# A change to a kernel

A Trainium2 kernel in raw Bass. Each change is traced through the code before it is run; then its result is given, and at the end why.

## The inputs

From the reference program:

~~~python
kernel_name = 'mk_seq_preln_d2_jaxref_r8_b31a83'
~~~

The reference program's inputs, by name, type and shape:

~~~text
L0_attn_x: float32 [16, 256, 128]
L0_attn_Wqkv: float32 [128, 384]
L0_attn_bqkv: float32 [384]
L0_attn_Wout: float32 [128, 128]
L0_attn_bout: float32 [128]
L0_ffn_wf: float32 [128, 128]
L0_ffn_uf: float32 [128, 128]
L0_ffn_bf: float32 [128]
L0_ffn_wi: float32 [128, 128]
L0_ffn_ui: float32 [128, 128]
L0_ffn_bi: float32 [128]
L0_ffn_wc: float32 [128, 128]
L0_ffn_uc: float32 [128, 128]
L0_ffn_bc: float32 [128]
L0_ffn_wo: float32 [128, 128]
L0_ffn_uo: float32 [128, 128]
L0_ffn_bo: float32 [128]
L0_ffn_in_c: float32 [128]
L1_attn_w_qkv: float32 [384, 128]
L1_attn_w_out: float32 [128, 128]
L1_ffn_Wr: float32 [128, 16]
L1_ffn_br: float32 [16]
L1_ffn_W1: float32 [16, 128, 256]
L1_ffn_b1: float32 [16, 256]
L1_ffn_W2: float32 [16, 256, 128]
L1_ffn_b2: float32 [16, 128]
~~~

## The kernel

This version passes the check below. Parts that the changes do not touch are left out, as marked.

~~~python
from contextlib import ExitStack
import concourse.bass as bass
from concourse import mybir
F32 = mybir.dt.float32
BF16 = mybir.dt.bfloat16
I32 = mybir.dt.int32
U32 = mybir.dt.uint32
ALU = mybir.AluOpType
ACT = mybir.ActivationFunctionType
AX = mybir.AxisListType
P = 128
B = 16
S = 256
D = 128
H = 16
HD = D // H
TT = S // P
EPS = 1e-5
NG = 4
SIDES = 2
SLOT = 16
WEIGHED_IN = {2: (0,), 3: (1,), 4: (2, 3), 6: (4,), 7: (5,)}
RING = 3
PARTS = 3
HALF = 2
ROWS = 64
MAX_ROW = ROWS - PARTS
PRODUCTS = 6
SCALE = HD ** -0.5
UNITS = 8
AHEAD = 5
DVE_BANK = (0, 1, 1, 1, 1, 0, 1, 1)
ROOT_STEPS = 6
IDLE_FOR_LAST = 5
IDLE_AT_END = 10
IDLE_IN_FILL = {-1: 14}
TWO_ONES = 1.0 + 0x3F80 / 2 ** 23
class Signal:
    def __init__(self, nc, ctx, name, per=1):
        self.sem = ctx.enter_context(nc.semaphore(name))
        self.per = per
    def at(self, b, part=None):
        value = b * self.per + (self.per if part is None else part)
        assert not isinstance(value, int) or value > 0
        return value
    def due(self, b, part=None):
        value = b * self.per + (self.per if part is None else part)
        return not isinstance(value, int) or value > 0
def steady(eng, t):
    eng.nop(nofuse=True)
def both_tokens(X, b):
    return X[:, bass.ds(2 * b, TT), :].rearrange("p i d -> p d i")
def root_begun(t, pool, var, root, mark, b):
    y, v = root[:, 0, :], root[:, 2, :]
    steady(pool, t)
    pool.tensor_scalar(v, var, 1.0 / D, EPS, ALU.mult, ALU.add).then_inc(mark.sem, 1)
    pool.wait_ge(mark.sem, mark.at(b, 1))
    pool.tensor_tensor(y, v, t["power"][:, 0:TT], ALU.pow).then_inc(mark.sem, 1)
def normalized_by_vector(dve, X, mv, root, dst, mark, norm, b):
    y, u, v = root[:, 0, :], root[:, 1, :], root[:, 2, :]
    dve.wait_ge(mark.sem, mark.at(b, 2))
    dve.tensor_tensor(u, y, y, ALU.mult).then_inc(mark.sem, 1)
    dve.wait_ge(mark.sem, mark.at(b, 3))
    dve.scalar_tensor_tensor(out=u, in0=u, scalar=-0.5, in1=v, op0=ALU.mult, op1=ALU.mult).then_inc(mark.sem, 1)
    dve.wait_ge(mark.sem, mark.at(b, 4))
    dve.scalar_tensor_tensor(out=y, in0=u, scalar=1.5, in1=y, op0=ALU.add, op1=ALU.mult).then_inc(mark.sem, 2)
    dve.wait_ge(mark.sem, mark.at(b))
    for i in range(TT):
        dve.tensor_scalar(dst[:, i, :], X[:, 2 * b + i, :], mv[:, i, 1:2], root[:, 0, i:i + 1], ALU.subtract, ALU.mult).then_inc(norm.sem, 1)
def inverse_root(t, pool, var, root, mark, b):
    y, u, v = root[:, 0, :], root[:, 1, :], root[:, 2, :]
    root_begun(t, pool, var, root, mark, b)
    pool.wait_ge(mark.sem, mark.at(b, 2))
    pool.tensor_tensor(u, y, y, ALU.mult).then_inc(mark.sem, 1)
    pool.wait_ge(mark.sem, mark.at(b, 3))
    pool.tensor_tensor(u, u, v, ALU.mult).then_inc(mark.sem, 1)
    pool.wait_ge(mark.sem, mark.at(b, 4))
    steady(pool, t)
    pool.tensor_scalar(u, u, -0.5, 1.5, ALU.mult, ALU.add).then_inc(mark.sem, 1)
    pool.wait_ge(mark.sem, mark.at(b, 5))
    pool.tensor_tensor(y, y, u, ALU.mult).then_inc(mark.sem, 1)
def identity(pool, t):
    pool.memset(t["power"][:, :], -0.5).then_inc(t["const_steps"].sem, 1)
    pool.memset(t["ident"][:, :], 0.0).then_inc(t["const_steps"].sem, 1)
    pool.wait_ge(t["const_steps"].sem, 2)
    pool.affine_select(out=t["ident"][:, :], in_=t["ident"][:, :], compare_op=ALU.not_equal, fill=1.0, base=0, pattern=[[-1, P]],
                       channel_multiplier=1).then_inc(t["consts"].sem, 1)
def constants(pool, t, w):
# ... lines 89 to 105 left out
    pool.affine_select(out=w["before"][:, :], in_=w["before"][:, :], compare_op=ALU.is_gt, fill=0.0, base=0,
                       pattern=[[1, P]], channel_multiplier=-1).then_inc(t["consts"].sem, 1)
    for step, (op, base, sign) in enumerate(((ALU.is_ge, 0, 1), (ALU.is_ge, HD - 1, -1))):
        m = w["kv_mask"][:, 0:D].rearrange("p (h d) -> p h d", d=HD)
        pool.affine_select(out=m, in_=m, compare_op=op, fill=0.0, base=base, pattern=[[-HD * sign, H], [0, HD]],
                           channel_multiplier=sign).then_inc(t["consts"].sem, 1)
        pool.affine_select(out=w["kv_mask"][:, D:D + H], in_=w["kv_mask"][:, D:D + H], compare_op=op, fill=0.0, base=base,
                           pattern=[[-HD * sign, H]], channel_multiplier=sign).then_inc(t["consts"].sem, 1)
        pool.wait_ge(t["consts"].sem, 5 + 2 * step)
def attention_and_recurrence(nc, ctx, t, out_dbg=None):
    def sb(name, shape, dt=F32):
        return ctx.enter_context(nc.sbuf_tensor(name, shape, dt))
    def sig(name, per=1):
        return Signal(nc, ctx, name, per)
    with ExitStack() as scope:
        def psum(name, cols=512):
            return scope.enter_context(nc.psum_tensor(name, [P, cols], F32))
        def tmp(name, shape, dt=F32):
            return scope.enter_context(nc.sbuf_tensor(name, shape, dt))
# ... lines 125 to 141 left out
        QS = [tmp(f"QS_{r}", [P, H // HALF, S], BF16) for r in range(RING)]
        KS = [tmp(f"KS_{r}", [P, H // HALF, S], BF16) for r in range(RING)]
        V = [tmp(f"V_{r}", [P, TT, H, 32]) for r in range(RING)]
# ... lines 145 to 149 left out
        OT = [tmp(f"OT_{r}", [P, SIDES, S]) for r in range(RING)]
# ... lines 151 to 162 left out
        scratch = [nc.dram_tensor(f"scratch_{r}", [2, PRODUCTS, HD, H * S], BF16).ap() for r in range(RING)]
        max_rows = nc.dram_tensor("max_rows", [PARTS, H, S], BF16).ap()
# ... lines 165 to 182 left out
        score_p, prob_s, pv_p = sig("score_p", 8), sig("prob_s", 8), sig("pv_p", 8)
        OT_s = sig("OT_s", SIDES)
        xb_s = sig("xb_s")
        OQ_p, rz_s, on_s = sig("OQ_p", 2), sig("rz_s", 2), sig("on_s", 2)
        onT_p, onT_s = sig("onT_p"), sig("onT_s")
        proj_p, x1_s = sig("proj_p"), sig("x1_s")
        stats_b, root_b, norm_b = sig("stats_b"), sig("root_b", ROOT_STEPS), sig("norm_b", 2)
        xn2T_p, xn2T_s, xn2T_k = sig("xn2T_p"), sig("xn2T_s"), sig("xn2T_k")
        gfi_p, gfi_s = sig("gfi_p"), sig("gfi_s", 2)
        gc_p, gc_s = sig("gc_p"), sig("gc_s")
        cell = sig("cell", 2)
        t["cell"] = cell
        LAST = B + 5
        PEEL = 6
        def pipeline(eng, iteration):
            rounds = (B - 2 - PEEL) // RING
            for n in range(-2, PEEL):
                iteration(n, n % RING)
            with eng.Fori(0, rounds, 1) as k:
                for c in range(RING):
                    iteration(k * RING + (PEEL + c), (PEEL + c) % RING)
            for n in range(PEEL + rounds * RING, LAST):
                iteration(n, n % RING)
        def active(n, lag):
            return not isinstance(n, int) or 0 <= n - lag < B
        def at(n, first):
            return isinstance(n, int) and n == first
        def load_bias(eng, dims):
            for d in dims:
                eng.dma_start(bqk[d * H:(d + 1) * H, :], t["bqk"].rearrange("(h v d) j -> d v h j", v=HALF, d=HD)[d]).then_inc(qk_w_in.sem, 16)
        def unit_of(n, r, s):
            lag = 1 if s < UNITS - AHEAD else 0
            return n - lag, (r - lag) % RING, (s + AHEAD) % UNITS, active(n, lag)
        last_gates = [p_misc, p_dve[1], p_out]
        block = scope.enter_context(nc.Block())
        @block.sync
        def _(sp):
            xv = t["x_dram"].rearrange("(b p i) d -> p b (i d)", p=P, i=TT)
            sp.dma_start(X[:, 0:2, :].rearrange("p (b i) d -> p b (i d)", i=TT), xv[:, 0:1, :]).then_inc(x_in[0].sem, 16)
            sp.dma_start(X[:, 2:4, :].rearrange("p (b i) d -> p b (i d)", i=TT), xv[:, 1:2, :]).then_inc(x_in[1].sem, 16)
            load_bias(sp, range(HD // 2, HD))
            sp.dma_start(bv[:, :], t["bv"].partition_broadcast(P)).then_inc(bv_in.sem, 16)
            sp.wait_ge(qk_w_in.sem, qk_w_in.at(0))
            sp.dma_start(X[:, 4:8, :].rearrange("p (b i) d -> p b (i d)", i=TT), xv[:, 2:4, :]).then_inc(x_in[2].sem, 16)
            def iteration(n, r):
                for step in range(5):
                    for dst, src in t["w2_loads"][2 * step:2 * step + 2] if at(n, step + 1) else []:
                        sp.dma_start(dst[tuple(slice(None) for _ in dst.shape)], src).then_inc(t["w2"]["loaded"].sem, 16)
                def write_parts(b, q, step, pieces):
                    sp.wait_ge(split.sem, split.at(b, step))
                    to = scratch[q].rearrange("j s d (h t) -> j (d h) s t", t=S)
                    for side, i, lo, hi in pieces:
                        source = part[:, 1, i:i + hi - lo, :] if side else part[:, 0, i:i + 1, :].broadcast_to([P, hi - lo, S])
                        sp.dma_start(to[side][:, lo:hi, :], source).then_inc(parts_out.sem, 16)
                if active(n, -1):
                    b, q = n + 1, (r + 1) % RING
                    if stack_in.due(b - 1):
                        sp.wait_ge(stack_in.sem, stack_in.at(b - 1))
                    write_parts(b, q, 1, ((1, 0, 5, 6), (0, 0, 0, 3)))
                if active(n, 1):
                    sp.wait_ge(maxT_s.sem, maxT_s.at(n - 1))
                    sp.dma_start(max_rows.rearrange("i h t -> (i h) t"), maxT[:, :]).then_inc(maxrow_out.sem, 16)
                if active(n, -1):
                    write_parts(n + 1, (r + 1) % RING, 3, ((1, 0, 3, 5), (0, 1, 3, 5)))
                    write_parts(n + 1, (r + 1) % RING, 4, ((1, 0, 0, 3), (0, 2, 5, 6)))
                if active(n, 1):
                    b, q = n - 1, (r - 1) % RING
                    sp.wait_ge(maxrow_out.sem, maxrow_out.at(b))
                    sp.wait_ge(stack_in.sem, stack_in.at(b))
                    for u in range(HALF):
                        row = u * ROWS + MAX_ROW
                        sp.dma_start(QS[q][row:row + PARTS, :, :], max_rows[:, u * H // HALF:(u + 1) * H // HALF, :]).then_inc(maxrow_in.sem, 16)
                if active(n, -1):
                    b, q = n + 1, (r + 1) % RING
                    sp.wait_ge(parts_out.sem, parts_out.at(b))
                    if isinstance(n, int) and b < RING:
                        sp.wait_ge(fill_set[q].sem, fill_set[q].at(0))
                    if score_p.due(b - RING):
                        sp.wait_ge(score_p.sem, score_p.at(b - RING))
                    for side, stack in ((1, KS[q]), (0, QS[q])):
                        rows = scratch[q][side].rearrange("s d c -> (s d) c")
                        for u in range(HALF):
                            sp.dma_start(stack[u * ROWS:u * ROWS + PRODUCTS * HD, :, :], rows[:, u * H // HALF * S:(u + 1) * H // HALF * S])\
                                .then_inc(stack_in.sem, 16)
                if at(n, 1):
                    sp.dma_start(X[:, 20:2 * B, :].rearrange("p (b i) d -> p b (i d)", i=TT), xv[:, 10:B, :]).then_inc(x_in[0].sem, 16)
                    sp.dma_start(gates_w[:, :, :], t["gates_w"]).then_inc(w_in.sem, 16)
                    sp.dma_start(gates_u[:, :, :], t["gates_u"]).then_inc(w_in.sem, 16)
                    sp.dma_start(gates_b[:, :], t["gates_b"]).then_inc(w_in.sem, 16)
                    sp.dma_start(c_start[:, :], t["in_c"]).then_inc(w_in.sem, 16)
                steady(sp, t)
            pipeline(sp, iteration)
        @block.gpsimd
        def _(pool):
            identity(pool, t)
            def setup():
                pool.memset(zeros[:, :], 0.0).then_inc(setup_done.sem, 1)
                pool.wait_ge(w_in.sem, w_in.at(0))
                pool.tensor_scalar(gates_uh[:, :, :], gates_u[:, :, :], 0.5, None, ALU.mult).then_inc(setup_done.sem, 1)
                pool.tensor_scalar(gates_bh[:, :], gates_b[:, :], 0.5, None, ALU.mult).then_inc(setup_done.sem, 1)
                pool.wait_ge(setup_done.sem, 3)
                pool.tensor_scalar(state[:, :], zeros[:, :], c_start[:, 0:1], 2.0, ALU.add, ALU.mult)\
                    .then_inc(setup_done.sem, 1)
            def layer_norm(b, mv, root, dst, rt, nm):
                wide = lambda m: m.rearrange("p (i o) -> p i o", o=1).broadcast_to([P, TT, D])
                pool.wait_ge(rt.sem, rt.at(b))
                steady(pool, t)
                pool.tensor_tensor(dst[:, :, :], X[:, bass.ds(2 * b, 2), :], wide(mv[:, :, 1]), ALU.subtract).then_inc(nm.sem, 1)
                pool.wait_ge(nm.sem, nm.at(b, 1))
                pool.tensor_tensor(dst[:, :, :], dst[:, :, :], wide(root[:, 0, :]), ALU.mult).then_inc(nm.sem, 1)
            def split_max(b, q):
                pool.wait_ge(max_s.sem, max_s.at(b))
# ... lines 295 to 307 left out
            def iteration(n, r):
                if active(n, 1):
                    split_max(n - 1, (r - 1) % RING)
                if active(n, -1) and not at(n, -1):
                    b, q = n + 1, (r + 1) % RING
                    pool.wait_ge(qk_s.sem, qk_s.at(b))
                    if parts_out.due(b - 1):
                        pool.wait_ge(parts_out.sem, parts_out.at(b - 1))
                    steady(pool, t)
                    pool.tensor_copy(part[:, :, 0, :], qk[q][:, :, :]).then_inc(split.sem, 1)
                    pool.wait_ge(split.sem, split.at(b, 1))
                    pool.tensor_tensor(rest[:, :, :], qk[q][:, :, :], part[:, :, 0, :], ALU.subtract).then_inc(split.sem, 1)
                    pool.wait_ge(split.sem, split.at(b, 2))
                    steady(pool, t)
                    pool.tensor_copy(part[:, :, 1, :], rest[:, :, :]).then_inc(split.sem, 1)
                    pool.wait_ge(split.sem, split.at(b, 3))
                    pool.tensor_tensor(part[:, :, 2, :], rest[:, :, :], part[:, :, 1, :], ALU.subtract).then_inc(split.sem, 1)
                if active(n, 4):
                    b = n - 4
                    pool.wait_ge(xn2T_s.sem, xn2T_s.at(b))
                    steady(pool, t)
                    pool.tensor_copy(XN2T[:, b, :], xn2T[:, :]).then_inc(xn2T_k.sem, 1)
                if active(n, -2):
                    b, q = n + 2, (r + 2) % RING
                    pool.wait_ge(stats_a.sem, stats_a.at(b))
                    (root_begun if at(b, 0) else inverse_root)(t, pool, mv1[q][:, :, 2], root1[q], root_a, b)
                    if xnT_p.due(b - RING):
                        pool.wait_ge(xnT_p.sem, xnT_p.at(b - RING))
                    if not at(b, 0):
                        layer_norm(b, mv1[q], root1[q], xn1[q], root_a, norm_a)
                if at(n, -2):
                    pool.wait_ge(qk_w_in.sem, qk_w_in.at(0))
                    pool.tensor_scalar(bqk_s[:, :], bqk[:, :], SCALE, None, ALU.mult).then_inc(bias_set.sem, 1)
                if at(n, 0):
                    constants(pool, t, t["w2"])
                if at(n, 3):
                    setup()
                if active(n, 2):
                    b, q = n - 2, (r - 2) % RING
                    if x1_s.due(b - RING):
                        pool.wait_ge(x1_s.sem, x1_s.at(b - RING))
                    steady(pool, t)
                    pool.tensor_tensor(xb[q][:, :, :], X[:, bass.ds(2 * b, 2), :],
                                       bo[:, :].rearrange("p (o d) -> p o d", o=1).broadcast_to([P, TT, D]), ALU.add)\
                        .then_inc(xb_s.sem, 1)
                if active(n, 3):
                    b, q = n - 3, r
                    pool.wait_ge(stats_b.sem, stats_b.at(b))
                    if at(b, B - 1):
                        root_begun(t, pool, mv2[q][:, :, 2], root2[q], root_b, b)
                    else:
                        inverse_root(t, pool, mv2[q][:, :, 2], root2[q], root_b, b)
                        if xn2T_p.due(b - RING):
                            pool.wait_ge(xn2T_p.sem, xn2T_p.at(b - RING))
                        layer_norm(b, mv2[q], root2[q], xn2[q], root_b, norm_b)
# ... lines 363 to 365 left out
            def layer_stats(b, mv, st, prev_norm):
                if prev_norm.due(b - RING):
                    dve.wait_ge(prev_norm.sem, prev_norm.at(b - RING))
                steady(dve, t)
                dve.bn_stats(mv[:, :, :], both_tokens(X, b)).then_inc(st.sem, 1)
            def row_max(b, q, u, buf):
                i, hp = u // 4, u % 4
                dve.wait_ge(max_p.sem, max_p.at(b, u + 1))
                if u == 0:
                    if msplit.due(b - RING):
                        dve.wait_ge(msplit.sem, msplit.at(b - RING))
                dve.tensor_reduce(negmax[q][:, i, :, 2 * hp:2 * hp + 2], p_dve[buf][:, :].rearrange("p (v w k) -> p v w k", v=HALF, k=S),
                                  AX.X, ALU.max, negate=True).then_inc(max_s.sem, 1)
            def first_split():
                dve.wait_ge(qk_s.sem, qk_s.at(0))
                dve.tensor_copy(part[:, :, 0, :], qk[0][:, :, :]).then_inc(split.sem, 1)
                dve.wait_ge(split.sem, split.at(0, 1))
                dve.tensor_tensor(rest[:, :, :], qk[0][:, :, :], part[:, :, 0, :], ALU.subtract).then_inc(split.sem, 1)
                dve.wait_ge(split.sem, split.at(0, 2))
                dve.tensor_copy(part[:, :, 1, :], rest[:, :, :]).then_inc(split.sem, 1)
                dve.wait_ge(split.sem, split.at(0, 3))
                dve.tensor_tensor(part[:, :, 2, :], rest[:, :, :], part[:, :, 1, :], ALU.subtract).then_inc(split.sem, 1)
            def step_cell(b):
                dve.wait_ge(gfi_s.sem, gfi_s.at(b))
                if at(b, 0):
                    dve.wait_ge(setup_done.sem, 4)
                dve.wait_ge(gc_s.sem, gc_s.at(b))
                dve.scalar_tensor_tensor(out=carried[:, :, :], in0=gate[:, :, :], scalar=1.0, in1=carry[:, :, :], op0=ALU.add, op1=ALU.mult)\
                    .then_inc(cell.sem, 1)
                dve.wait_ge(cell.sem, cell.at(b, 1))
                dve.scalar_tensor_tensor(out=state[:, :], in0=carried[:, 0, :], scalar=0.5, in1=carried[:, 1, :], op0=ALU.mult, op1=ALU.add)\
                    .then_inc(cell.sem, 1)
            def quotient(b, i):
                dve.wait_ge(OQ_p.sem, OQ_p.at(b, i + 1))
                if onT_p.due(b - 1):
                    dve.wait_ge(onT_p.sem, onT_p.at(b - 1))
                heads = p_dve[0][:, 0:S].rearrange("p (h c) -> p h c", c=SLOT)
                dve.reciprocal(rz[:, i, :], heads[:, :, HD]).then_inc(rz_s.sem, 1)
                dve.wait_ge(rz_s.sem, rz_s.at(b, i + 1))
                dve.tensor_tensor(on[:, i, :].rearrange("p (h d) -> p h d", d=HD), heads[:, :, 0:HD],
                                  rz[:, i, :].rearrange("p (h o) -> p h o", o=1).broadcast_to([P, H, HD]), ALU.mult)\
                    .then_inc(on_s.sem, 1)
            def iteration(n, r):
                for i in range(4):
                    if at(n, (-2, -1, 0, 2)[i]):
                        dve.wait_ge(x_in[i].sem, 16)
                if at(n, PEEL - 1):
                    dve.wait_ge(x_in[0].sem, 32)
                for s in range(8):
                    b, q, u, on_now = unit_of(n, r, s)
                    if on_now:
                        row_max(b, q, u, DVE_BANK[s])
                    if s == 0 and active(n, 5):
                        step_cell(n - 5)
                    if s in (1, 2) and active(n, 3):
                        quotient(n - 3, s - 1)
                    if s == 3 and active(n, 0):
                        dve.wait_ge(v_p.sem, v_p.at(n))
                        if pv_p.due(n - RING):
                            dve.wait_ge(pv_p.sem, pv_p.at(n - RING))
                        if isinstance(n, int) and n < RING:
                            dve.wait_ge(t["v_set"].sem, 2 * n + 2)
                        if at(n, 0):
                            dve.wait_ge(bv_in.sem, bv_in.at(0))
                        dve.tensor_tensor(V[r][:, :, :, SLOT:SLOT + HD], p_dve[0][:, 0:S].rearrange("p (i h d) -> p i h d", i=TT, d=HD),
                                          bv[:, :].rearrange("p (o h d) -> p o h d", o=1, d=HD).broadcast_to([P, TT, H, HD]), ALU.add)\
                            .then_inc(v_s.sem, 1)
                    if s == 4 and active(n, -2):
                        q = (r + 2) % RING
                        layer_stats(n + 2, mv1[q], stats_a, norm_a)
                        if at(n, -2):
                            dve.memset(QS[0][:, :, :].bitcast(F32), 0.0).then_inc(fill_set[0].sem, 1)
                            normalized_by_vector(dve, X, mv1[0], root1[0], xn1[0], root_a, norm_a, 0)
                        if at(n, -1):
                            first_split()
                    for q in range(RING):
                        if s == 5 and at(n, (-2, -1, -1)[q]):
                            if q:
                                dve.memset(QS[q][:, :, :].bitcast(F32), 0.0).then_inc(fill_set[q].sem, 1)
                            dve.memset(KS[q][:, :, :].bitcast(F32), TWO_ONES).then_inc(fill_set[q].sem, 1)
                            dve.memset(V[q][:, :, :, :], 0.0).then_inc(t["v_set"].sem, 1)
                            dve.wait_ge(t["v_set"].sem, 2 * q + 1)
                            dve.memset(V[q][:, :, :, SLOT + HD:SLOT + HD + 1], 1.0).then_inc(t["v_set"].sem, 1)
                    if s == 6 and active(n, 3):
                        b = n - 3
                        dve.wait_ge(proj_p.sem, proj_p.at(b))
                        dve.wait_ge(xb_s.sem, xb_s.at(b))
                        dve.tensor_tensor(X[:, bass.ds(2 * b, 2), :], p_dve[0][:, 0:S].rearrange("p (i d) -> p i d", i=TT), xb[r][:, :, :], ALU.add)\
                            .then_inc(x1_s.sem, 1)
                    if s == 7 and active(n, 3):
                        b = n - 3
                        dve.wait_ge(x1_s.sem, x1_s.at(b))
                        layer_stats(b, mv2[r], stats_b, norm_b)
                        if at(b, B - 1):
                            dve.wait_ge(xn2T_p.sem, xn2T_p.at(b - RING))
                            normalized_by_vector(dve, X, mv2[r], root2[r], xn2[r], root_b, norm_b, b)
            pipeline(dve, iteration)
        @block.scalar
        def _(act):
# ... lines 465 to 470 left out
            def later_loads():
                act.dma_start(bo[:, :], t["bout"].partition_broadcast(P)).then_inc(w_in.sem, 16)
                act.dma_start(Wout[:, :], t["Wout"]).then_inc(w_in.sem, 16)
            def iteration(n, r):
# ... lines 475 to 541 left out
            def copy_out(b, q, side):
                act.wait_ge(pv_p.sem, pv_p.at(b, 4 * side + 4))
                if side == 0:
                    if OQ_p.due(b - RING):
                        act.wait_ge(OQ_p.sem, OQ_p.at(b - RING))
                act.activation(OT[q][:, side, :], p_out[:, 0:S], ACT.Copy).then_inc(OT_s.sem, 1)
            pipeline(act, iteration)
        @block.tensor
        def _(pe):
            def scores(b, q, s):
                g, kt = s // 2, s % 2
                if prob_s.due(b, s):
                    pe.wait_ge(prob_s.sem, prob_s.at(b, s))
                for w in range(2):
                    for v in range(HALF):
                        rows, h = slice(v * ROWS, (v + 1) * ROWS), 2 * g + w
                        mm = pe.matmul(p_exp[:, (2 * v + w) * S:(2 * v + w + 1) * S], KS[q][rows, h, kt * P:(kt + 1) * P], QS[q][rows, h, :],
                                       start=True, stop=True)
                mm.then_inc(score_p.sem, 1)
# ... lines 561 to 575 left out
            def maxima(b, q, u, buf):
                i, hp = u // 4, u % 4
                for w in range(2):
                    for v in range(HALF):
                        rows, h = slice(v * ROWS, v * ROWS + MAX_ROW), 2 * hp + w
                        mm = pe.matmul(p_dve[buf][:, (2 * v + w) * S:(2 * v + w + 1) * S], QS[q][rows, h, i * P:(i + 1) * P], KS[q][rows, h, :],
                                       start=True, stop=True)
                mm.then_inc(max_p.sem, 1)
            def bank_free(n, s):
# ... lines 585 to 602 left out
                elif s == 7:
                    pe.wait_ge(max_s.sem, max_s.at(n, 4))
            def turn(dst, src):
                for i in range(TT):
                    mm = pe.transpose(dst[:, i * P:(i + 1) * P], src[:, i, :], ident[:, :])
                return mm
            def for_act(n, r, s):
                b3, b4 = n - 3, n - 4
# ... lines 611 to 729 left out
            def iteration(n, r):
                if at(n, -1):
                    pe.wait_ge(consts.sem, 1)
                for _ in range(IDLE_IN_FILL.get(n, 0) if isinstance(n, int) else 0):
                    pe.matmul(p_exp[:, 0:P], ident[:, :], ident[:, :], start=True, stop=True)
                for s in range(8):
                    if active(n, 2):
                        if s == 0:
                            pe.wait_ge(maxrow_in.sem, maxrow_in.at(n - 2))
                        scores(n - 2, (r - 2) % RING, s)
                    b, q, u, on_now = unit_of(n, r, s)
                    if on_now:
                        bank_free(n, s)
                        if at(b, 0) and u == 0:
                            for _ in range(IDLE_IN_FILL[-1]):
                                pe.matmul(p_exp[:, 0:P], ident[:, :], ident[:, :], start=True, stop=True)
                        if u == 0:
                            pe.wait_ge(stack_in.sem, stack_in.at(b))
                            if isinstance(n, int) and n < RING:
                                pe.wait_ge(fill_set[q].sem, fill_set[q].at(0))
                        maxima(b, q, u, DVE_BANK[s])
                    if s == 0 and active(n, 3):
                        weigh(n - 3, r, 6)
                        weigh(n - 3, r, 7)
                    for u in WEIGHED_IN.get(s, ()) if active(n, 2) else ():
                        weigh(n - 2, (r - 2) % RING, u)
                    if s == 2 and not active(n, 2):
                        for_dve(n, r, s)
                        for_act(n, r, s)
                    else:
                        for_act(n, r, s)
                        for_dve(n, r, s)
            pipeline(pe, iteration)
E = 16
HID = 256
TOP = 2
TOKENS = B * S
REGION = TOKENS + P
TILES = 80
ROW = D + 2
NOWHERE = 4 * TOKENS
PAIR = 2
Z2 = 3 * D
PACK = 4
PLAN_STEPS = 19
STRIDE = REGION // P
PLACE_BITS = 10
END_BITS = 13
FIRST_PADS = 4
IDLE_AT_PLAN = 10
IDLE_TURNS = 18
FILL = 3
EXPERT = HID + 2 + 2 * D
EXPERT_ROW = EXPERT + D // 2
def linear_attention_and_routing(nc, ctx, t):
    def sig(name, per=1):
        return Signal(nc, ctx, name, per)
    with ExitStack() as scope:
        def psum(name, cols=512):
            return scope.enter_context(nc.psum_tensor(name, [P, cols], F32))
        def tmp(name, shape, dt=F32):
            return scope.enter_context(nc.sbuf_tensor(name, shape, dt))
# ... lines 792 to 839 left out
        t["row_s"] = row_s
        table, pads, pads_first = t["table"], t["pads"], t["pads_first"]
        fill_set, bsplit = sig("fill_set", 2), sig("bsplit", 6)
        bparts, brest = tmp("bparts", [E, PARTS, D], BF16), tmp("brest", [E, D])
        sel_s, ids_up = sig("sel_s"), sig("ids_up")
        def active(n, lag):
            return not isinstance(n, int) or 0 <= n - lag < B
        def at(n, first):
            return isinstance(n, int) and n == first
        def pipeline(eng, iteration, deepest):
            for n in range(B + deepest):
                iteration(n, n % PAIR)
        def plan_tiles(dve):
            n = [0]
            def then(ins):
                n[0] += 1
                ins.then_inc(plan.sem, 1)
                dve.wait_ge(plan.sem, n[0])
# ... lines 858 to 890 left out
            dve.wait_ge(row_s.sem, 5)
            dve.tensor_copy(tablei[:, :, :], tablef[:, :, 0:TILES]).then_inc(table.sem, 1)
        def fill_pads(eng, pairs):
            eng.wait_ge(plan.sem, plan.at(0, 4))
            eng.wait_ge(fill_set.sem, fill_set.at(0))
            for pair in pairs:
                word = eng.value_load(endi[0:1, 2 * pair:2 * pair + 1], min_val=0, max_val=(TOKENS << END_BITS) + TOKENS)
                for k in range(2):
                    rows = nc.s_assert_within((word >> END_BITS * k) & ((1 << END_BITS) - 1), 0, TOKENS,
                                              skip_runtime_bounds_check_because="no expert has more rows than there are tokens")
                    place = rows + (2 * pair + k) * REGION
                    eng.dma_start(disp[bass.ds(place, P), :], w["fill"][:, :])\
                        .then_inc(pads_first.sem if pair < FIRST_PADS // 2 else pads[pair % 2].sem, 16)
        def banks_free(pe):
            pe.wait_ge(x3T_s.sem, x3T_s.at(B - 1))
            pe.wait_ge(qfT_s.sem, qfT_s.at(B - 1))
            pe.wait_ge(onT3_s.sem, onT3_s.at(B - 1))
            pe.wait_ge(x4T_s.sem, x4T_s.at(B - 1))
            pe.wait_ge(t_s.sem, t_s.at(B - 1))
            pe.wait_ge(v3_s.sem, v3_s.at(B - 1))
            pe.wait_ge(kv_s.sem, kv_s.at(B - 1))
            pe.wait_ge(o_s.sem, o_s.at(B - 1))
            pe.wait_ge(x3_s.sem, x3_s.at(B - 1))
            pe.wait_ge(t["row_s"].sem, 5)
            pe.wait_ge(pos_s.sem, pos_s.at(B - 1, 2))
        def sums_free(dve):
            dve.wait_ge(res.sem, res.at(B - 1))
        then = experts(nc, ctx, scope, t, ([p_ta, p_tb], [p_qkv[:, 0:512], p_qkv[:, 512:1024]], [p_kvo, p_u, p_h, p_r]),
                       dict(pe=banks_free, dve=sums_free))
        block = scope.enter_context(nc.Block())
        @block.sync
        def _(sp):
            sp.dma_start(w["b_all"][:, :], t["b2_dram"][0]).then_inc(w["biases_in"].sem, 16)
            for dst, src in t["w3_loads"]:
                sp.dma_start(dst, src).then_inc(w["loaded3"].sem, 16)
            sp.wait_ge(fill_set.sem, fill_set.at(0))
            sp.dma_start(disp[E * REGION:E * REGION + P, :], w["fill"][:, :]).then_inc(w["loaded3"].sem, 16)
            sp.wait_ge(bsplit.sem, bsplit.at(0))
            for i in range(PARTS):
                sp.dma_start(w["bp"][i:i + 1, :, :].bitcast(BF16), bparts[:, i, :]).then_inc(w["loaded3"].sem, 16)
            fill_pads(sp, (0, 2, 4))
            then["sp"](sp)
        @block.gpsimd
        def _(pool):
            pool.wait_ge(w["loaded"].sem, w["loaded"].at(0))
            for r in range(PAIR):
                pool.memset(KVones[r][:, :, D:D + H], 1.0).then_inc(s2.sem, 1)
# ... lines 938 to 944 left out
            pool.memset(w["bp"][:, :, :], 0.0).then_inc(bsplit.sem, 1)
            pool.wait_ge(w["biases_in"].sem, w["biases_in"].at(0))
            pool.tensor_copy(bparts[:, 0, :], w["b_all"][:, :]).then_inc(bsplit.sem, 1)
            pool.wait_ge(bsplit.sem, bsplit.at(0, 2))
# ... lines 949 to 955 left out
            def scatter(q, i, k):
                pool.indirect_dma_start(out=disp, out_offset=bass.IndirectOffsetOnAxis(ap=pos[q][:, i, k:k + 1], axis=0),
                                        in_=pay[q][:, k, i, :], in_offset=None).then_inc(sent[q].sem, 16)
            def root_power(m, q):
                if not (active(m, 0) or active(m, 3)):
                    return
                if active(m, 0):
                    pool.wait_ge(st3.sem, st3.at(m))
# ... lines 964 to 973 left out
            def iteration(n, r):
                o = 1 - r
                if active(n, 5):
                    b = n - 5
                    pool.wait_ge(pos_s.sem, pos_s.at(b))
                    if ids_up.due(b - PAIR, 1):
                        pool.wait_ge(ids_up.sem, ids_up.at(b - PAIR))
                    steady(pool, t)
                    scatter(o, 0, 0)
                root_power(n, r)
                if active(n, 5):
                    scatter(o, 0, 1)
                if active(n, 5):
                    scatter(o, 1, 0)
                if active(n, 4 + PAIR) and active(n, 4):
                    b = n - 4
                    pool.wait_ge(sent[b % PAIR].sem, sent[b % PAIR].at(b // PAIR - 1))
                    steady(pool, t)
                    pool.tensor_scalar(pay[r][:, :, :, D + 1].bitcast(I32), pay[r][:, :, :, D + 1].bitcast(I32), float(PAIR * TOP * TT), None, ALU.add)\
                        .then_inc(ids_up.sem, 1)
                if active(n, 5):
                    scatter(o, 1, 1)
# ... lines 996 to 998 left out
        def _(dve):
            def root_step(m, q, step):
                if not (active(m, 0) or active(m, 3)):
                    return
                y, u, shift, v = (root[q][:, j, :] for j in range(4))
                if step == 0:
                    dve.wait_ge(power_s.sem, power_s.at(m))
                    dve.tensor_tensor(u, y, y, ALU.mult).then_inc(nw.sem, 1)
                else:
                    dve.wait_ge(nw.sem, nw.at(m, step))
                    if step == 1:
                        dve.scalar_tensor_tensor(out=u, in0=u, scalar=-0.5, in1=v, op0=ALU.mult, op1=ALU.mult).then_inc(nw.sem, 1)
                    elif step == 2:
                        dve.scalar_tensor_tensor(out=y, in0=u, scalar=1.5, in1=y, op0=ALU.add, op1=ALU.mult).then_inc(nw.sem, 1)
                    else:
                        dve.scalar_tensor_tensor(out=shift, in0=mv[q][:, :, 1], scalar=-1.0, in1=y, op0=ALU.mult, op1=ALU.mult).then_inc(nw.sem, 1)
            def wide(ap, shape):
                return ap.broadcast_to(shape)
            def iteration(n, r):
                o = 1 - r
                outs = p_kvo[:, :].rearrange("p (i c) -> p i c", i=TT)
                if at(n, 0):
                    dve.wait_ge(w["loaded"].sem, w["loaded"].at(0))
                    dve.tensor_scalar(uoh[:, :], w["uo"][:, :], 0.5, None, ALU.mult).then_inc(mv_set.sem, 1)
                    for q in range(PAIR):
# ... lines 1024 to 1031 left out
                if active(n, 2):
# ... lines 1033 to 1036 left out
                    qkp = p_qkv[:, :].rearrange("p (i c) -> p i c", i=TT)[:, :, 0:2 * D]
                    dve.tensor_tensor(t1[:, :, :], qkp, w["cosf"][:, :, :], ALU.mult).then_inc(t_s.sem, 1)
                if active(n, 2):
                    halves = [x.rearrange("p i (g a d) -> p i g a d", a=2, d=HD // 2)
                              for x in (p_qkv[:, :].rearrange("p (i c) -> p i c", i=TT)[:, :, 0:2 * D], t2[:, :, :], w["sinf"][:, :, :])]
                    dve.tensor_tensor(halves[1][:, :, :, 0, :], halves[0][:, :, :, 1, :], halves[2][:, :, :, 0, :], ALU.mult)\
                        .then_inc(t_s.sem, 1)
# ... lines 1044 to 1050 left out
                if active(n, 5):
                    b = n - 5
                    dve.wait_ge(lg_p.sem, lg_p.at(b))
                    dve.tensor_tensor(logits[:, :, :], p_r[:, 0:TT * E].rearrange("p (i e) -> p i e", i=TT),
                                      wide(w["br"][:, :].rearrange("p (o e) -> p o e", o=1), [P, TT, E]), ALU.add).then_inc(lg_s.sem, 1)
                if active(n, 2):
                    halves = [x.rearrange("p i (g a d) -> p i g a d", a=2, d=HD // 2)
                              for x in (p_qkv[:, :].rearrange("p (i c) -> p i c", i=TT)[:, :, 0:2 * D], t2[:, :, :], w["sinf"][:, :, :])]
                    dve.tensor_tensor(halves[1][:, :, :, 1, :], halves[0][:, :, :, 0, :], halves[2][:, :, :, 1, :], ALU.mult)\
                        .then_inc(t_s.sem, 1)
# ... lines 1061 to 1267 left out
        def _(pe):
            if t["cell"].due(B - 1):
                pe.wait_ge(t["cell"].sem, t["cell"].at(B - 1))
            pe.wait_ge(w["loaded"].sem, w["loaded"].at(0))
            def turn(dst, src):
                for i in range(TT):
                    mm = pe.transpose(dst[:, i * P:(i + 1) * P], src[:, i, 0:P], ident[:, :])
                return mm
            def iteration(n, r):
                o = 1 - r
# ... lines 1278 to 1391 left out
def experts(nc, ctx, scope, t, banks, before):
    def sig(name, per=1):
        return Signal(nc, ctx, name, per)
    def tmp(name, shape, dt=F32):
        return scope.enter_context(nc.sbuf_tensor(name, shape, dt))
# ... lines 1397 to 1399 left out
    NP = TILES // 2
# ... lines 1401 to 1407 left out
    NB = 4
    yb = [own[i][:, :, :].rearrange("p h c -> p (h c)")[:, 0:NB * TOP * D].rearrange("p (n c) -> p n c", n=NB) for i in range(2 * B // NB)]
    p_x, p_hid, p_y = banks
    table, pads, pads_first = t["table"], t["pads"], t["pads_first"]
    rows_in = [sig(f"rows_in{i}", 32) for i in range(R3)]
    x_p, x_s, w_s, hid_p, hid_s, y_p, y_s = sig("x_p"), sig("x_s"), sig("w_s"), sig("hid_p"), sig("hid_s"), sig("y_p"), sig("y_s")
    yout = [sig(f"yout{i}", 32) for i in range(R3)]
    yb_in = [sig(f"yb_in{i}", 16) for i in range(2 * B // NB)]
    sum_s, out_done = sig("sum_s", 2), sig("out_done")
    def pipeline(eng, step, deepest=2):
        for k in range(2):
            for r in range(R3):
                step(k * R3 + r, k, r)
        with eng.Fori(2, NP // R3, 1) as k:
            for r in range(R3):
                step(k * R3 + r, k, r)
        for r in range(deepest):
            step(None, NP // R3, r)
    def behind(i, k, r, lag):
        last = i is None
        i = NP + r if last else i
        if isinstance(i, int) and (i < lag or i - lag >= NP):
            return []
        return [(i - lag, (r - lag) % R3, k if r >= lag else k - 1)]
    def experts_of(eng, held, j, r):
        if r % 2 == 0 or not held:
            held["step"], held["word"] = r, eng.value_load(tablei[0:1, 0, bass.ds(2 * j, 1)], min_val=0, max_val=E ** PACK - 1)
        return [(held["word"] >> 4 * (2 * (r - held["step"]) + h)) & (E - 1) for h in range(2)]
    def expert_pool(pool):
        def step(i, k, r):
            if i is None:
                return
            pool.wait_ge(y_s.sem, y_s.at(i))
            steady(pool, t)
            for h in range(2):
                pool.indirect_dma_start(out=back, out_offset=bass.IndirectOffsetOnAxis(ap=rows[r][:, h, D + 1:ROW].bitcast(U32), axis=0), in_=y[r][:, h, :],
                                        in_offset=None, bounds_check=TOP * TOKENS - 1, oob_is_err=False).then_inc(yout[r].sem, 16)
        pipeline(pool, step)
    def expert_sp(sp):
        sp.wait_ge(table.sem, 1)
        def step(i, k, r):
            if i is None:
                return
            if isinstance(i, int) and 2 * i == FIRST_PADS:
                for q in range(2):
                    sp.wait_ge(pads[q].sem, pads[q].at(0))
            word = sp.value_load(tablei[0:1, 1, bass.ds(2 * i, 1)], min_val=0, max_val=(1 << 2 * PLACE_BITS) - 1)
            if isinstance(i, int) and i == 0:
                sp.wait_ge(w["loaded3"].sem, w["loaded3"].at(0))
                sp.wait_ge(pads_first.sem, pads_first.at(0))
                for q in range(PAIR):
# ... lines 1459 to 1462 left out
            for h in range(2):
                at = nc.s_assert_within((word >> PLACE_BITS * h) & ((1 << PLACE_BITS) - 1), 0, E * STRIDE,
                                        skip_runtime_bounds_check_because="plan_tiles clamps every place to E * STRIDE") * P
                sp.dma_start(rows[r][:, h, :], disp[bass.ds(at, P), :]).then_inc(rows_in[r].sem, 16)
        pipeline(sp, step)
        for r in range(R3):
            if yout[r].due(NP // R3 - 1):
# ... lines 1470 to 1478 left out
    def expert_dve(dve):
        before["dve"](dve)
        dve.wait_ge(table.sem, 1)
        dve.wait_ge(w["loaded3"].sem, w["loaded3"].at(0))
        held = {}
        def step(i, k, r):
            if i is not None:
                es = experts_of(dve, held, i, r)
# ... lines 1487 to 1491 left out
            for j, q, kq in behind(i, k, r, 4):
# ... lines 1493 to 1495 left out
                dve.tensor_tensor(y[q][:, :, :], p_y[q % 4][:, 0:2 * D].rearrange("p (h d) -> p h d", h=2),
                                  rows[q][:, :, D:D + 1].broadcast_to([P, 2, D]), ALU.mult).then_inc(y_s.sem, 1)
        pipeline(dve, step, 4)
        for c in range(2 * B // NB):
            sl = X[:, c * NB:(c + 1) * NB, :]
# ... lines 1501 to 1504 left out
    def expert_act(act):
        def turned(i, k, r):
            if i is not None:
                act.wait_ge(x_p.sem, x_p.at(i))
                if hid_p.due(i - R3):
                    act.wait_ge(hid_p.sem, hid_p.at(i - R3))
                act.activation(xT[r][:, :], p_x[r % 2][:, 0:2 * P], ACT.Copy).then_inc(x_s.sem, 1)
        def hidden(i, k, r):
            for j, q, _ in behind(i, k, r, 1):
                act.wait_ge(hid_p.sem, hid_p.at(j))
                act.wait_ge(w_s.sem, w_s.at(j))
                if y_p.due(j - R3):
                    act.wait_ge(y_p.sem, y_p.at(j - R3))
                for h in range(2):
                    for c in range(2):
                        done = act.activation(hid[q][:, h, c, :], p_hid[q % 2][:, (2 * h + c) * P:(2 * h + c + 1) * P], ACT.Gelu,
                                              bias=own[q][:, h, HID + c:HID + c + 1])
                done.then_inc(hid_s.sem, 1)
        def step(i, k, r):
            if isinstance(i, int) and i <= FILL:
                hidden(i, k, r)
                turned(i, k, r)
            else:
                turned(i, k, r)
                hidden(i, k, r)
        pipeline(act, step)
    def expert_pe(pe):
        before["pe"](pe)
        pe.wait_ge(w["loaded3"].sem, w["loaded3"].at(0))
        pe.wait_ge(table.sem, 1)
        for _ in range(IDLE_TURNS):
            pe.matmul(p_x[1][:, 0:P], ident[:, :], ident[:, :], start=True, stop=True)
        def turn(i, k, r):
            if i is not None:
                pe.wait_ge(rows_in[r].sem, rows_in[r].at(k))
                if x_s.due(i - 2):
                    pe.wait_ge(x_s.sem, x_s.at(i - 2))
                for h in range(2):
                    mm = pe.transpose(p_x[r % 2][:, h * P:(h + 1) * P], rows[r][:, h, 0:D], ident[:, :])
                mm.then_inc(x_p.sem, 1)
        def hidden(i, k, r):
            for j, q, _ in behind(i, k, r, 1):
                pe.wait_ge(x_s.sem, x_s.at(j))
                pe.wait_ge(w_s.sem, w_s.at(j))
                if hid_s.due(j - 2):
                    pe.wait_ge(hid_s.sem, hid_s.at(j - 2))
                for h in range(2):
                    for c in range(2):
                        mm = pe.matmul(p_hid[q % 2][:, (2 * h + c) * P:(2 * h + c + 1) * P], own[q][:, h, c * P:(c + 1) * P],
                                       xT[q][:, h * P:(h + 1) * P], start=True, stop=True)
                mm.then_inc(hid_p.sem, 1)
        def outputs(i, k, r):
            for j, q, _ in behind(i, k, r, 2):
                if y_s.due(j - 4):
                    pe.wait_ge(y_s.sem, y_s.at(j - 4))
                pe.wait_ge(hid_s.sem, hid_s.at(j))
                for h in range(2):
                    dst = p_y[q % 4][:, h * D:(h + 1) * D]
                    pe.matmul(dst, w["ones16"][:, :], own_b2[q][:, h, :], start=True, stop=False)
                    for c in range(2):
                        first = HID + 2 + c * D
                        mm = pe.matmul(dst, hid[q][:, h, c, :], own[q][:, h, first:first + D], start=False, stop=(c == 1))
                mm.then_inc(y_p.sem, 1)
        def step(i, k, r):
            if isinstance(i, int) and i <= FILL:
                hidden(i, k, r)
                outputs(i, k, r)
                turn(i, k, r)
            else:
                turn(i, k, r)
                hidden(i, k, r)
                outputs(i, k, r)
        pipeline(pe, step)
    return dict(pool=expert_pool, sp=expert_sp, dve=expert_dve, act=expert_act, pe=expert_pe)
def program(nc, x, Wqkv, bqk, bv, Wout, bout, gates_w, gates_u, gates_b, in_c, wo, uo, bo, Wqkv2, Wout2, Wr, br, W1, W2, b2, cosf, sinf, out):
    with ExitStack() as ctx:
        def sb(name, shape, dt=F32):
            return ctx.enter_context(nc.sbuf_tensor(name, shape, dt))
        t = dict(x_dram=x, Wqkv=Wqkv, bqk=bqk, bv=bv, Wout=Wout, bout=bout, gates_w=gates_w, gates_u=gates_u, gates_b=gates_b,
                 in_c=in_c, out=out)
        t["X"], t["XN2T"], t["state"] = sb("X", [P, 2 * B, D]), sb("XN2T", [P, B, S]), sb("carry", [P, 2, S])
        t["carry"] = carry = t["state"]
        t["state"] = carry[:, 0, :]
        t["ident"], t["ident16"] = sb("ident", [P, P]), sb("ident16", [P, P], BF16)
        t["disp"] = nc.dram_tensor("disp", [E * REGION + P, ROW], F32).ap()
        t["back"] = nc.dram_tensor("back", [TOP * TOKENS, D], F32).ap()
        t["count"], t["power"] = sb("count", [P, E]), sb("power", [P, 2 * TT])
        w = t["w2"] = dict(wo=sb("wo", [P, D]), uo=sb("uo", [P, D]), bo=sb("bo2", [P, 1]), Wqkv2=sb("Wqkv2", [P, 3 * D]),
                           Wout2=sb("Wout2", [P, D]), Wr=sb("Wr", [P, E]), br=sb("br", [P, E]), cosf=sb("cosf", [P, TT, 2 * D]),
                           sinf=sb("sinf", [P, TT, 2 * D]), kv_mask=sb("kv_mask", [P, D + H]),
                           before=sb("before", [P, P], BF16), ones16=sb("ones16", [P, P], BF16), iota_e=sb("iota_e", [P, E]),
                           iota_t=sb("iota_t", [P, 1]), region=sb("region", [P, E]), one_row=sb("one_row", [1, P]),
                           loaded=Signal(nc, ctx, "loaded", 16 * 9), loaded3=Signal(nc, ctx, "loaded3", 16 * 6), biases_in=Signal(nc, ctx, "biases_in", 16))
        for name in ("consts", "v_set", "count_set", "const_steps"):
            t[name] = Signal(nc, ctx, name)
        t["n_consts"] = 7
        t["w2_loads"] = [(w["wo"], wo), (w["uo"], uo), (w["bo"], bo), (w["Wqkv2"], Wqkv2), (w["Wout2"], Wout2), (w["Wr"], Wr),
                         (w["br"], br[0].partition_broadcast(P)), (w["cosf"], cosf), (w["sinf"], sinf)]
        t["W1_dram"], t["b2_dram"] = W1, b2
        t["tablei"], t["table"], t["pads"] = sb("tablei", [1, 2, TILES], I32), Signal(nc, ctx, "table"), [Signal(nc, ctx, f"pad{q}", 16 * (E - FIRST_PADS) // 2) for q in range(2)]
        t["pads_first"] = Signal(nc, ctx, "pads_first", 16 * FIRST_PADS)
        attention_and_recurrence(nc, ctx, t)
        w.update(expert=sb("expert", [P, E, EXPERT_ROW]), b_all=sb("b_all", [E, D]),
                 fill=sb("fill", [P, ROW]))
        w["bp"] = w["expert"][:, :, EXPERT:EXPERT_ROW]
        t["w3_loads"] = [(w["expert"][:, :, 0:HID + 2], W1),
                         (w["expert"][:, :, HID + 2:EXPERT].rearrange("p e (c d) -> p e c d", c=2), W2)]
        linear_attention_and_routing(nc, ctx, t)
def kernel(**inputs):
    import numpy as np
    import concourse.bacc as bacc
    from concourse.bass_utils import run_bass_kernel_spmd
    g = {k: np.asarray(v) for k, v in inputs.items()}
    ffn = lambda name: g["L0_ffn_" + name]
    bqkv = g["L0_attn_bqkv"]
    angle = np.arange(S, dtype=np.float32)[:, None] * (1.0 / 10000.0 ** (np.arange(0, HD, 2, dtype=np.float32) / HD))[None, :]
    cos, sin = np.cos(angle), np.sin(angle)
    factors = np.array([SCALE, 1.0], np.float32)[None, :, None, None, None]
    full = lambda lo, hi: np.broadcast_to(factors * np.stack([lo, hi], 1)[:, None, None], (S, 2, H, 2, HD // 2))
    table = lambda a: np.ascontiguousarray(a.reshape(P, TT, 2 * D)).astype(np.float32)
    b1 = g["L1_ffn_b1"].reshape(E, 2, P).transpose(2, 0, 1)
    laid = {
        "x": g["L0_attn_x"].reshape(TOKENS, D),
        "Wqkv": g["L0_attn_Wqkv"], "bqk": bqkv[:2 * D].reshape(2, P).T, "bv": bqkv[2 * D:],
        "Wout": g["L0_attn_Wout"], "bout": g["L0_attn_bout"],
        "gates_w": np.stack([ffn("wf").T, ffn("wi").T, ffn("wc").T], 1),
        "gates_u": np.stack([ffn("uf").T, ffn("ui").T, ffn("uc").T], 1),
        "gates_b": np.stack([ffn("bf"), ffn("bi"), ffn("bc")], 1),
        "in_c": ffn("in_c").reshape(P, 1),
        "wo": ffn("wo").T, "uo": ffn("uo").T, "bo": ffn("bo").reshape(P, 1),
        "Wqkv2": g["L1_attn_w_qkv"].T, "Wout2": g["L1_attn_w_out"].T,
        "Wr": g["L1_ffn_Wr"], "br": g["L1_ffn_br"].reshape(1, E),
        "W1": np.concatenate([g["L1_ffn_W1"].transpose(1, 0, 2), b1], 2),
        "W2": g["L1_ffn_W2"].reshape(E, 2, P, D).transpose(2, 0, 1, 3),
        "b2": g["L1_ffn_b2"].reshape(1, E, D),
        "cosf": table(full(cos, cos)), "sinf": table(full(-sin, sin)),
    }
    nc = bacc.Bacc("TRN2", target_bir_lowering=False, num_devices=1)
    arrays, args = {}, []
    for name, a in laid.items():
        a = np.ascontiguousarray(a)
        arrays[f"in_{name}_dram"] = a
        args.append(nc.dram_tensor(f"in_{name}_dram", a.shape, mybir.dt.from_np(a.dtype), kind="ExternalInput").ap())
    args.append(nc.dram_tensor("out_dram", (TOKENS, D), F32, kind="ExternalOutput").ap())
    program(nc, *args)
    result = run_bass_kernel_spmd(nc, [arrays], core_ids=[0])
    return result.results[0]["out_dram"].reshape(B, S, D)
~~~

## The check

Each version is built for the chip and then run in the instruction-level simulator with its race detector on. The run must end, and the outputs must be finite and agree with the reference within bounds. A version can fail by a data race, a semaphore race, a deadlock, NaN or inf, wrong values, a read of memory that it has not written, or a refusal by the build. The simulator fills memory that was never written with NaN and refuses most reads of bytes that still belong to an earlier tile. The race detector takes semaphore waits and drains, with what follows from them, as order. Queue order serves between TensorE's matmuls and transposes, except in the row-tile case below; on another engine it does not order a compute instruction's write after an earlier compute instruction's read, whatever the distance. It also counts as data races, when nothing orders them, two engines on one PSUM bank and 32-partition quadrant, reads included; two matmuls from different row tiles of one tiling mode into one bank and quadrant; and two Pool instructions in which different Q7 cores both read or both write the same 16 partitions, the cores being counted from each operand's start partition. A wait on an engine's compute instruction covers its earlier compute instructions. Most reads of SBUF or PSUM bytes last written under another tensor's name are refused, padding included.

## Change 1, to the kernel above

~~~diff
--- before.py
+++ after.py
@@ -225,7 +225,7 @@
             sp.wait_ge(qk_w_in.sem, qk_w_in.at(0))
             sp.dma_start(X[:, 4:8, :].rearrange("p (b i) d -> p b (i d)", i=TT), xv[:, 2:4, :]).then_inc(x_in[2].sem, 16)
             def iteration(n, r):
-                for step in range(5):
+                for step in range(6):
                     for dst, src in t["w2_loads"][2 * step:2 * step + 2] if at(n, step + 1) else []:
                         sp.dma_start(dst[tuple(slice(None) for _ in dst.shape)], src).then_inc(t["w2"]["loaded"].sem, 16)
                 def write_parts(b, q, step, pieces):
@@ -1594,12 +1594,14 @@
                            sinf=sb("sinf", [P, TT, 2 * D]), kv_mask=sb("kv_mask", [P, D + H]),
                            before=sb("before", [P, P], BF16), ones16=sb("ones16", [P, P], BF16), iota_e=sb("iota_e", [P, E]),
                            iota_t=sb("iota_t", [P, 1]), region=sb("region", [P, E]), one_row=sb("one_row", [1, P]),
-                           loaded=Signal(nc, ctx, "loaded", 16 * 9), loaded3=Signal(nc, ctx, "loaded3", 16 * 6), biases_in=Signal(nc, ctx, "biases_in", 16))
+                           loaded=Signal(nc, ctx, "loaded", 16 * 11), loaded3=Signal(nc, ctx, "loaded3", 16 * 6), biases_in=Signal(nc, ctx, "biases_in", 16))
         for name in ("consts", "v_set", "count_set", "const_steps"):
             t[name] = Signal(nc, ctx, name)
+        def neighbours(dst, src):
+            return [(dst[i * P // TT:(i + 1) * P // TT, :, :], src[:, i, :].rearrange("(p i) c -> p i c", i=TT)) for i in range(TT)]
         t["n_consts"] = 7
         t["w2_loads"] = [(w["wo"], wo), (w["uo"], uo), (w["bo"], bo), (w["Wqkv2"], Wqkv2), (w["Wout2"], Wout2), (w["Wr"], Wr),
-                         (w["br"], br[0].partition_broadcast(P)), (w["cosf"], cosf), (w["sinf"], sinf)]
+                         (w["br"], br[0].partition_broadcast(P)), *neighbours(w["cosf"], cosf), *neighbours(w["sinf"], sinf)]
         t["W1_dram"], t["b2_dram"] = W1, b2
         t["tablei"], t["table"], t["pads"] = sb("tablei", [1, 2, TILES], I32), Signal(nc, ctx, "table"), [Signal(nc, ctx, f"pad{q}", 16 * (E - FIRST_PADS) // 2) for q in range(2)]
         t["pads_first"] = Signal(nc, ctx, "pads_first", 16 * FIRST_PADS)
@@ -1621,7 +1623,7 @@
     cos, sin = np.cos(angle), np.sin(angle)
     factors = np.array([SCALE, 1.0], np.float32)[None, :, None, None, None]
     full = lambda lo, hi: np.broadcast_to(factors * np.stack([lo, hi], 1)[:, None, None], (S, 2, H, 2, HD // 2))
-    table = lambda a: np.ascontiguousarray(a.reshape(P, TT, 2 * D)).astype(np.float32)
+    table = lambda a: np.ascontiguousarray(a.reshape(TT, P, 2 * D).transpose(1, 0, 2)).astype(np.float32)
     b1 = g["L1_ffn_b1"].reshape(E, 2, P).transpose(2, 0, 1)
     laid = {
         "x": g["L0_attn_x"].reshape(TOKENS, D),
~~~

### Trace

1. The diff, hunk by hunk.
   - Hunk 1: the SP load loop goes from `range(5)` to `range(6)`, slicing `t["w2_loads"]` two at a time, gated by `at(n, step + 1)`.
   - Hunk 2a: semaphore `loaded` goes from `per` 16*9 = 144 to 16*11 = 176.
   - Hunk 2b: a new helper `neighbours` splits a table load into two 64-partition DMAs. `cosf` and `sinf` (SBUF [128, 2, 256] fp32) now take two entries each.
   - Hunk 3: the host `table` lays rows out as `reshape(TT, P, 2 * D).transpose(1, 0, 2)`.

2. Host layout: does each token's row still reach its old place? Before, `a.reshape(P, TT, 2 * D)` gave partition p, slot j the token 2p + j, which matches `x` under "(b p i) d". Now DRAM [p', i] holds token 128i + p'. `src[:, i, :]` is [128, 256], and "(p i) c -> p i c" makes p' = 2p + j, so the source row is token 128i + 2p + j. The destination is partition `i * P // TT` + p = 64i + p, slot j, which needs token 2(64i + p) + j = 128i + 2p + j. The two are equal. For i = 1, p = 63, j = 1 both give 255. The values are right.

3. Shapes and legality. Destination slices are [0:64] and [64:128] by 2 by 256; the source is [64, 2, 256] with steps 1024, 512, 1, the last dim contiguous at 1 KiB runs. The partition is dim 0 of the SBUF side only, as the Trainium skill's DMA page demands. `dst` is now an access pattern rather than a tensor handle; `dst.shape` has three dims and a full slice of each leaves it unchanged. fp32 to fp32 on SP involves no cast. The two halves write disjoint partitions, so no race arises between them. SBUF allocation does not grow.

4. Count of entries: wo, uo, bo, Wqkv2, Wout2, Wr, br are 7, plus 2 for cosf and 2 for sinf, giving 11. Slices by step: 0 takes 0:2, 1 takes 2:4, 2 takes 4:6, 3 takes 6:8 (br, cosf half 0), 4 takes 8:10 (cosf half 1, sinf half 0), 5 takes 10:12, which is only index 10, sinf half 1. Six steps do cover the list, provided every gate fires.

5. Do the gates fire? `at(n, first)` is `isinstance(n, int) and n == first`. Steps 0 to 4 need n = 1 to 5; step 5 needs an integer n = 6. In `pipeline`, `for n in range(-2, PEEL)` with `PEEL = 6` gives integers -2 to 5. Next, rounds = (16 - 2 - 6) // 3 = 2, and `eng.Fori(0, rounds, 1) as k` calls `iteration(k * RING + (PEEL + c), ...)`: iterations 6 to 11 with a runtime k, not a Python int. The tail `range(PEEL + rounds * RING, LAST)` is integers 12 to 20. An integer 6 is never passed.

6. Trips by hand. n = 1 issues wo and uo, `loaded` up to 32; n = 3 reaches 96; n = 5 issues cosf half 1 and sinf half 0, reaching 160. The iteration for 6 is traced with k symbolic, `at(n, 6)` is False, and the conditional yields `[]`. At n = 12 to 20 no gate equals any step. The final value of `loaded` from these DMAs is 10 * 16 = 160. In the old code the last step was n = 5, just inside the peel, and 9 * 16 = 144 matched.

7. Who waits? `w["loaded"].at(0)` is 0 * 176 + 176 = 176. The second phase has `pool.wait_ge(w["loaded"].sem, w["loaded"].at(0))` as Pool's first instruction, the same wait on DVE at `at(n, 0)`, and one on PE after the `cell` wait. Could something else add 16? The visible lines increment `loaded` only in the SP loop. Parts of `constants` and the act block are left out, but the old total of 144 was exactly met by nine loads, so nothing printed suggests a further source.

8. Does anything fail sooner? The attention phase reads neither cosf nor sinf in the printed code, and its own semaphores are untouched. The unwritten sinf partitions 64 to 127 would be read for the `t2` product, but DVE stands behind the 176 wait, so that read is never reached. SP's second-phase loads may proceed, while PE, Pool and DVE stay blocked.

9. Weighing: the layout arithmetic and operands hold, while the sixth pair of loads falls one iteration past the peeled range and is never emitted. `loaded` stops at 160 against waits for 176 on three engines, on every schedule. The forecast is a hang at the start of the second phase, ahead of any read of the missing half table.

Verdict before the run: it deadlocks (chance of passing: 2 in 100).

### Result

The version deadlocked.

~~~text
DeadlockException: Deadlock detected!
simulate(): machine quiescent with 59 timeline(s) still parked — deadlock:
  core 0 I-10412: parked on SemWait { wait: SyncWait { sync_type: semaphore, id: 100, ant_name: Some("loaded"), wait_mode: sem_ge_imm, wait_value: Some(176), wait_reg: None }, receive_overhead_ns: 29 }
  core 0 I-5710: parked on SemWait { wait: SyncWait { sync_type: semaphore, id: 214, ant_name: Some("fill_set"), wait_mode: sem_ge_imm, wait_value: Some(2), wait_reg: None }, receive_overhead_ns: 0 }
  core 0 I-6666: parked on SemWait { wait: SyncWait { sync_type: semaphore, id: 100, ant_name: Some("loaded"), wait_mode: sem_ge_imm, wait_value: Some(176), wait_reg: None }, receive_overhead_ns: 35 }
[cut]
~~~

## Trying a fix

Step 5 found it: the sixth gate needs an integer 6, which `pipeline` never passes. The message's waits on `loaded` for 176 meet step 6's 160; the `fill_set` wait for 2 is likely behind Pool's. The message is cut. A repair must issue the eleventh load within the peeled integers.

~~~diff
--- before.py
+++ after.py
@@ -227,5 +227,5 @@
             def iteration(n, r):
                 for step in range(6):
-                    for dst, src in t["w2_loads"][2 * step:2 * step + 2] if at(n, step + 1) else []:
+                    for dst, src in t["w2_loads"][2 * step:2 * step + 2] if at(n, step) else []:
                         sp.dma_start(dst[tuple(slice(None) for _ in dst.shape)], src).then_inc(t["w2"]["loaded"].sem, 16)
                 def write_parts(b, q, step, pieces):
~~~

The six gates now fire at n = 0 to 5, all integers in the peel, so eleven loads add 176 to `loaded` and every wait for it can pass. Each pair starts one iteration earlier, into tensors of their own that no printed line reads before that wait, so no new race is expected. What remains is the table layout, now read for the first time; the index arithmetic of step 2 supports it. Chance of passing: 94 in 100.

The patched version passed the check.

The pass confirms that six gates at n = 0 to 5 emit all eleven loads, and that the new layout gives right values; the patched version was not run on a chip. It cures the fault and keeps the whole change, giving up only the old start at n = 1. The try said that a repair must issue the eleventh load within the peeled integers; that is too strict, since `pipeline` also passes the integers 12 to 20 after the loop, and the waits for 176 come in the second phase. By the printed code, a wider slice per step would also emit all eleven loads, and so would `PEEL = 7`, with which `rounds` is still 2 and 6 is a Python int. Left-out lines may depend on `PEEL`. The try called the `fill_set` wait "likely behind Pool's", a guess at left-out lines.

## Why change 1 failed

A load issued under a test for a Python int exists only if `pipeline` passes that int while the program is built; inside `eng.Fori` with a runtime `k`, as here, the test is silently false. The rule comes from the code of `at` and `pipeline`. Before the change, nine loads in five slices ended on the last integer of the peel, with room for one more load in the last slice; the change added two. A chip would hang too (not run): no instruction supplies the last 16, and the Trainium skill's page "Debugging Trainium Hangs" names an unsatisfiable semaphore wait as a usual cause.

The trace in hindsight. The forecast was right. Step 5 decided it, by setting the sixth gate against the peeled range; steps 6 and 7 turned that into the shortfall and the blocked engines. Step 7 leaned partly on left-out lines for other increments of `loaded`; the parked waits settle that none made up the missing 16. Step 9 speaks of a sixth pair of loads; the sixth slice holds a single load, as step 4 counted. The patched version keeps the new layout and the split loads, so its pass also bears out the row arithmetic of step 2 and the operand shapes of step 3.

To carry over. When a list of loads grows and is issued by iteration number under a Python-int test, check that `pipeline` passes every number needed as a Python int, before or after the runtime loop, and recount the emitted increments against the signal's total.
